# A change to a kernel

A Trainium2 kernel in raw Bass. Each change is traced through the code before it is run; then its result is given, and at the end why.

## The inputs

From the reference program:

~~~python
kernel_name = 'mk_conv_attn_hybrid_d4_conv_nhwc96_4543e3'
~~~

The reference program's inputs, by name, type and shape:

~~~text
x: float32 [4, 64, 64, 96]
L0_conv_in_proj_w: float32 [384, 96]
L0_conv_conv_w: float32 [192, 1, 3, 3]
L0_conv_conv_b: float32 [192]
L0_conv_x_proj_w: float32 [4, 38, 192]
L0_conv_dt_w: float32 [4, 192, 6]
L0_conv_dt_b: float32 [4, 192]
L0_conv_A_logs: float32 [768, 16]
L0_conv_Ds: float32 [768]
L0_conv_ln_w: float32 [192]
L0_conv_ln_b: float32 [192]
L0_conv_out_proj_w: float32 [96, 192]
L1_conv_in_proj_w: float32 [384, 96]
L1_conv_conv_w: float32 [192, 1, 3, 3]
L1_conv_conv_b: float32 [192]
L1_conv_x_proj_weight: float32 [4, 38, 192]
L1_conv_dt_projs_weight: float32 [4, 192, 6]
L1_conv_dt_projs_bias: float32 [4, 192]
L1_conv_A_logs: float32 [768, 16]
L1_conv_Ds: float32 [768]
L1_conv_ln_gamma: float32 [192]
L1_conv_ln_beta: float32 [192]
L1_conv_out_proj_w: float32 [96, 192]
L2_attn_Wqkv: float32 [96, 288]
L2_attn_bqkv: float32 [288]
L2_attn_Wff: float32 [96, 96]
L2_attn_bff: float32 [96]
L2_ffn_W1: float32 [384, 96]
L2_ffn_b1: float32 [384]
L2_ffn_W2: float32 [96, 384]
L2_ffn_b2: float32 [96]
L3_attn_Wqkv: float32 [96, 288]
L3_attn_bqkv: float32 [288]
L3_attn_Wff: float32 [96, 96]
L3_attn_bff: float32 [96]
L3_ffn_W1: float32 [384, 96]
L3_ffn_b1: float32 [384]
L3_ffn_W2: float32 [96, 384]
L3_ffn_b2: float32 [96]
~~~

## The kernel

This version passes the check below. Parts that the changes do not touch are left out, as marked.

~~~python
from contextlib import ExitStack
import concourse.bass as bass
from concourse import mybir
ALU = mybir.AluOpType
ACT = mybir.ActivationFunctionType
F32 = mybir.dt.float32
BF16 = mybir.dt.bfloat16
F16 = mybir.dt.float16
F8 = mybir.dt.float8e5
CH = 96
SIDE = 64
L = SIDE * SIDE
PAD = SIDE + 2
D = 2 * CH
NS = 16
RANK = 6
K = 4
TAPS = 9
HID = 4 * CH
HT = HID // 128
T = 1024
B = 512
NCH = L // T
STEPS = K * NCH
DB = 32
NQ = NS // 4
NG = 3
GT = 2 * NQ
NT = NG * GT
NP = NT // 2
TAIL = NCH - 1
RS, RH, RD, RP = 2, 3, 3, 4
C8 = L // B
ROWS = B // SIDE
XD = CH
XROWS = CH + RANK
YB, SLOT, PB, SB = 0, 1, 5, 6
UNITS = 4
MM = 2 * TAPS + 2
UEND = (TAPS - 1, TAPS, 2 * TAPS, 2 * TAPS + 1)
def scan_order(nb):
    assert nb % 2 == 0
    return [(b, l) for p in range(0, nb, 2) for l in range(2) for b in (p, p + 1)]
# ... lines 44 to 60 left out
    def __init__(self, bank, gate, attn, at):
        half = "p (h t) -> p h t"
        self.bank = bank
        self.zq = gate[0:CH, 0:1024].rearrange(half, h=2)
        self.ys = gate[0:CH, 1024:2048].rearrange(half, h=2)
        self.xa = attn[0:CH, 0:B]
        self.sq = attn[0:CH, B:2 * B]
        self.kvs = attn[:, 1024:1792].rearrange("p (t n) -> p t n", n=D)
        self.h16 = attn[:, 1024:1792].bitcast(F16).rearrange("p (m t) -> p m t", m=HT)
        self.hq = attn[:, at:at + 384].bitcast(F8).rearrange("p (m t) -> p m t", m=HT)
        self.xq = attn[0:CH, at + 384:at + 512].bitcast(F8)
        self.y16 = attn[0:CH, at + 512:at + 768].bitcast(F16)
class Job:
    def __init__(self, n, loaded, saved):
        self.pre, self.post, self.attn = n["pre"], n["post"], n["attn"]
        self.saves, self.outs, self.loads = n["saves"], n["outs"], n["loads"]
        self.loaded, self.saved = loaded, saved
# ... lines 78 to 104 left out
def image_block(l, k, c, size):
    return L - size * (c + 1) if l == 0 and k >= 2 else size * c
def to_scan(l, k, dst, src):
    if l == 0:
        d = dst if k < 2 else dst[:, ::-1]
        if k % 2 == 0:
            return [(d, src)]
        return [(d.rearrange("p (w h) -> p w h", h=SIDE), src.rearrange("p (h w) -> p w h", h=SIDE))]
    if k == 0:
        return [(dst, src)]
    s = 2 ** k
    d = dst.rearrange("p (hb wb hi wi) -> p hb wb hi wi", wb=SIDE // s, hi=s, wi=s)
    v = src.rearrange("p (hb hi wb wi) -> p hb wb hi wi", hi=s, wb=SIDE // s, wi=s)
    return [(d[:, n], v[:, n]) for n in range(T // SIDE // s)]
def to_image(l, k, dst, src):
    if l == 0:
        return [(dst if k < 2 else dst[:, ::-1], src)]
    if k == 0:
        return [(dst, src)]
    s = 2 ** k
    d = dst.rearrange("p (hb hi wb wi) -> p hb wb hi wi", hi=s, wb=SIDE // s, wi=s)
    v = src.rearrange("p (hb wb hi wi) -> p hb wb hi wi", wb=SIDE // s, hi=s, wi=s)
    return [(d[:, n], v[:, n]) for n in range(ROWS // s)]
def on_pool(n):
    return n % GT >= GT - 2
def others(n):
    return (GT - 2) * (n // GT) + min(n % GT, GT - 2)
def other(m):
    return GT * (m // (GT - 2)) + m % (GT - 2)
def carries(n):
    w, i = divmod(n, NT)
    k, c = divmod(w, NCH)
    return NT * (k * TAIL + min(c, TAIL)) + (i if c < TAIL else 0)
PRE_GN = 16
LEAD = 14
X_LEAD = 8
POST_EVERY = 39
SUMS = (1, 3, 0, 2, K)
SUM_AT = (0, 2, 4, 8, 10)
A1_EVERY, A2_EVERY, FF_EVERY = 9, 1, 12
LANES = 3
POST_LANES, A1_LANES, FF_LANES = 13, 4, 6
def late(w):
    return w % STEPS == 0 or w in (2, 3)
def prep_places(w):
    return (8, 11, 2, 21) if late(w) else (-10, -6, 4, 14)
HEAD = 4
HEAD_RATE = 4
HEAD_TICKS = PRE_GN + HEAD * MM // HEAD_RATE + 4
def conv_tick(m, overlapped):
    if overlapped:
        return m
    return m // HEAD_RATE if m < HEAD * MM else HEAD_TICKS - PRE_GN + m - HEAD * MM
def follow(*sides):
    for side in sides:
        yield from side
def build_program(nc, a, out):
# ... lines 162 to 164 left out
    NSC = len(order)
    W = NSC * STEPS
    def dram(name, shape):
        return nc.dram_tensor(name, shape, F32, kind="Internal").ap()
# ... lines 169 to 175 left out
    with ctx:
        def sb(name, shape, dt=F32):
            return ctx.enter_context(nc.sbuf_tensor(name, shape, dt))
        def sem(name):
            return ctx.enter_context(nc.semaphore(name))
        def after(e, s, n):
            if n > 0:
                e.wait_ge(s, n)
# ... lines 184 to 242 left out
        def flat(v):
            return v[:, :, :].rearrange("p r t -> p (r t)")
# ... lines 245 to 265 left out
        ps = ctx.enter_context(nc.psum_tensor("ps", [128, 8, B], F32))
        def slot(n):
            b = SLOT + 2 * (n % RS)
            return ps[:, b:b + 2, :].rearrange("p b t -> p (b t)")
        def lane(c, overlapped):
            return lanes[0 if overlapped else c % LANES]
        def through(m, c, overlapped):
            return m - min(c, 0 if overlapped else LANES - 1)
        def tn(c, overlapped):
            return tnl[c % 2] if overlapped else tnt[c]
        def sum_buffer(m, n, overlapped):
            if overlapped:
                i = n % 5
                r = i % 3
                return yk[r], yk_in[r], 32 * (m + 1 if r == 2 else 2 * m + i // 3 + 1)
            t, r = divmod(n, len(ykt))
            return ykt[r], ykt_in[r], 32 * (t + 1)
        def half(h, w):
            return 2 * (w % 2) + h
        def chunk(c):
            return xb[:, 1 + ROWS * c:1 + ROWS * (c + 1), 1:1 + SIDE]
        def rows(v):
            return v.rearrange("p (r w) -> p r w", w=SIDE)
# ... lines 289 to 339 left out
        before = jobs_of(order, plan)
        def beside(jobs, stages, overlapped):
            if overlapped:
                for _ in range(LEAD):
                    yield
            for kind, n in jobs:
                yield from stages[kind](n, overlapped)
        def run(side):
            for _ in side:
                pass
        def conv_ticks(overlapped):
            return conv_tick(C8 * MM - 1, overlapped) + 5
        def unit_tick(c, v, overlapped):
            return conv_tick(c * MM + UEND[v], overlapped)
        def post_lead(overlapped):
            return X_LEAD if overlapped else 0
        def post_every(overlapped):
            return POST_EVERY if overlapped else POST_LANES
        def a1_every(overlapped):
            return A1_EVERY if overlapped else A1_LANES
        def ff_every(overlapped):
            return FF_EVERY if overlapped else FF_LANES
        def post_ticks(overlapped):
            return post_every(overlapped) * (C8 - 1) + 39
        def a1_ticks(overlapped):
            return a1_every(overlapped) * (C8 - 1) + 12
        def ff_ticks(overlapped):
            return ff_every(overlapped) * (C8 - 1) + 18
        def landed(m, c, one, of_lane, size, overlapped):
            return (one, size * (m + 1)) if overlapped else (of_lane[c % LANES], size * (c // LANES + 1))
        def switches(j):
            return sum(order[n][1] != order[n - 1][1] for n in range(1, j + 1))
        def switched(j):
            return j > 0 and order[j][1] != order[j - 1][1]
        def x_lead(job, overlapped):
            return X_LEAD if job.loaded and overlapped else 0
# ... lines 376 to 378 left out
        def _(sp):
            n = 0
            def load(dst, src):
                nonlocal n
                sp.dma_start(dst, src).then_inc(w_in, 16)
                n += 1
# ... lines 385 to 412 left out
            def load_x(done, src):
                after(sp, cu_p, C8 * UNITS * done.pre)
                after(sp, x_out, 16 * done.saves)
                after(sp, o_out, 16 * done.outs)
                sp.wait_ge(set_g, 1)
                sp.dma_start(xb[:, 1:1 + SIDE, 1:1 + SIDE], rows(src)).then_inc(x_in, 16)
# ... lines 419 to 436 left out
            def post_load(j, n, overlapped):
                l = order[j][1]
                c, i = divmod(n, 5)
                m = C8 * before["post", j].post + c
                if not overlapped:
                    after(sp, yt_v, (n - len(ykt)) // 5 + 1)
                elif i == 2:
# ... lines 444 to 458 left out
            def post(j, overlapped):
# ... lines 460 to 463 left out
                after(sp, fy_a, C8 * done.attn)
                if not overlapped:
                    sp.wait_ge(scan_v, W * NT)
                    sp.wait_ge(red_p, W * NP)
# ... lines 468 to 472 left out
                for tick in range(post_ticks(overlapped)):
                    for c in range(C8):
# ... lines 475 to 478 left out
                        if overlapped and s in (12, 14, 31) and c + 1 < C8:
                            post_load(j, 5 * (c + 1) + (12, 14, 31).index(s), True)
                        if not overlapped and s == 12:
                            for n in range(5 * c + len(ykt), min(5 * (c + 1) + len(ykt), 5 * C8)):
                                post_load(j, n, False)
# ... lines 484 to 492 left out
            def attn(N, overlapped):
                b, l = divmod(N, 2)
                done = before["attn", N]
                M = C8 * N
# ... lines 497 to 540 left out
            def store_c(hf, w):
                sp.wait_ge(xd_a, 2 * w + hf + 1)
                sp.dma_start(bc_d[w % 2, :, B * hf:B * (hf + 1)], xdf[0:2 * NS, :]).then_inc(c_out, 16)
            def load_c(q, w):
                after(sp, prod_g, NT * (w - 1) + 2 * GT + 2 * q + 2)
                sp.wait_ge(c_out, 32 * (w + 1))
                sp.dma_start(crep[:, q, :], bc_d[w % 2, NS + 4 * q:NS + 4 * q + 4, :].partition_broadcast(DB)).then_inc(crep_in[q], 16)
            def load_b(w):
                after(sp, bup_g, 2 * NG * w)
                sp.wait_ge(c_out, 32 * (w + 1))
                sp.dma_start(brep[:, :], bc_d[w % 2, NS - 4:NS, :].partition_broadcast(DB)).then_inc(brep_in, 16)
            def load_group(g, w):
                G = NG * w + g
# ... lines 554 to 565 left out
            def store_y(g, w):
                s, k, c = w // STEPS, w % STEPS // NCH, w % NCH
                E = NG * w + g
                sp.wait_ge(ye_a, E + 1)
                for hf in range(2):
                    t0 = image_block(order[s][1], k, 2 * c + hf, B)
                    sp.dma_start(y_d[s, k][2 * DB * g:2 * DB * (g + 1), t0:t0 + B],
                                 yst[64 * hf:64 * (hf + 1), :]).then_inc(y_out, 16)
# ... lines 574 to 584 left out
            for w in range(W):
# ... lines 586 to 591 left out
                for i in range(NT):
                    if i == 0:
                        load_group(1, w)
                    if i == 1:
                        load_c(NQ - 1, w)
                        if w + 1 < W and late(w + 1):
                            load_u(w + 1)
                    if i == 6 and w + 2 < W and not late(w + 2):
                        load_u(w + 2)
                    if i == 4 and w:
# ... lines 602 to 625 left out
        def _(pe):
            pe.wait_ge(w_in, NWEIGHTS * 16)
            pe.wait_ge(set_v, SET_V)
            def side_banks(done):
                after(pe, ev_a, C8 * UNITS * done.pre)
                after(pe, px_v, C8 * done.post)
                after(pe, fy_a, C8 * done.attn)
            def pre(j, overlapped):
# ... lines 634 to 646 left out
                for tick in range(conv_ticks(overlapped)):
                    for m in range(C8 * MM):
# ... lines 649 to 653 left out
                        U = (C8 * done.pre + c) * UNITS + v
# ... lines 655 to 664 left out
                                           xb[:, c * ROWS + t // 3:c * ROWS + t // 3 + ROWS, t % 3:t % 3 + SIDE],
                                           start=(t == 0), stop=(t == TAPS - 1))
                        else:
                            mm = pe.matmul(bank, wz[:, l, h * CH:(h + 1) * CH], chunk(c), start=True, stop=True)
                        if t in (TAPS - 1, TAPS):
                            mm.then_inc(cu_p, 1)
                    yield
            def post(j, overlapped):
                b, l = order[j]
                done = before["post", j]
                for _ in range(post_lead(overlapped)):
                    yield
                side_banks(done)
                if not overlapped:
                    pe.wait_ge(scan_v, W * NT)
                for tick in range(post_ticks(overlapped)):
                    for c in range(C8):
                        s = tick - post_every(overlapped) * c
                        m = C8 * done.post + c
                        bank = lane(c, overlapped).bank
                        at = s - s % 2
                        h = s % 2
                        if overlapped and at in SUM_AT:
                            i = SUM_AT.index(at)
                            k = SUMS[i]
                            buf, arrived, n = sum_buffer(m, 5 * c + i, overlapped)
                            if h == 0:
                                pe.wait_ge(arrived, n)
                                if i == 0:
                                    after(pe, px_v, through(m, c, overlapped))
                            v = buf[:, h, :]
                            if l == 0 and k in (1, 3):
                                v = v.rearrange("p (w r) -> p r w", r=ROWS)
                            mm = pe.matmul(ps[0:CH, bank + h, :], eye[:, :] if k < K else dg[:, l, h, :], v,
                                           start=(i == 0), stop=(i == K))
                            if h == 1:
                                mm.then_inc(sm_p, 1)
                        if s in (15, 17):
                            h = (s - 15) // 2
                            if h == 0 and overlapped:
                                pe.wait_ge(ys_a, m + 1)
                            elif h == 0:
                                pe.wait_ge(yt_v, c + 1)
                                after(pe, px_v, through(m, c, overlapped))
                            pe.matmul(ps[0:CH, bank + h, :], cen[:, :], lane(c, overlapped).ys[:, h, :], start=True, stop=False)
                            mm = pe.matmul(ps[0:CH, bank + h, :], crs[:, :], lane(c, overlapped).ys[:, 1 - h, :], start=False, stop=True)
                            if h == 1:
                                mm.then_inc(ct_p, 1)
                        if s in (21, 22):
                            h = s - 21
                            if h == 0:
                                pe.wait_ge(xc_a, m + 1)
                            mm = pe.matmul(ps[0:CH, bank, :], o192[:, :], lane(c, overlapped).zq[:, h, :], start=(h == 0), stop=(h == 1))
                            if h == 1:
                                mm.then_inc(pv_p, 1)
                        if s in (35, 36):
                            h = s - 35
                            if h == 0:
                                pe.wait_ge(pg_g, m + 1)
                            mm = pe.matmul(ps[0:CH, bank + 1, :], wo[:, l, h, :], lane(c, overlapped).ys[:, h, :], start=(h == 0), stop=(h == 1))
                            if h == 1:
                                mm.then_inc(pj_p, 1)
                    yield
            def attn(N, overlapped):
                l = N % 2
                done = before["attn", N]
                M = C8 * N
                for _ in range(x_lead(done, overlapped)):
                    yield
                side_banks(done)
                for tick in range(a1_ticks(overlapped)):
                    for c in range(C8):
                        s, m = tick - a1_every(overlapped) * c, M + c
                        v = lane(c, overlapped)
                        if s == 0:
                            if done.loaded:
                                pe.wait_ge(x_in, 16 * (done.loads + 1))
                            elif l == 0:
                                pe.wait_ge(px_v, C8 * (done.post - 1) + c + 1)
                            else:
                                pe.wait_ge(fx_g, M - C8 + c + 1)
                            if overlapped:
                                after(pe, kv_a, 2 * m - 1)
                            else:
                                after(pe, kv_a, 2 * through(m, c, overlapped))
                            pe.matmul(ps[0:CH, v.bank, :], cen96[:, :], chunk(c), start=True, stop=True).then_inc(ac_p, 1)
                        if s == 2:
                            pe.wait_ge(as_a, m + 1)
                            after(pe, am_v, through(m, c, overlapped))
                            pe.matmul(ps[0:CH, v.bank + 1, :], o96[:, :], v.sq, start=True, stop=True).then_inc(av_p, 1)
                        if s in (6, 7):
                            r = s - 6
                            if r == 0:
                                pe.wait_ge(at_v, m + 1)
                            for t in range(2):
                                mm = pe.matmul(ps[:, v.bank + r, t * D:(t + 1) * D],
                                               tn(c, overlapped)[:, (2 * r + t) * 128:(2 * r + t + 1) * 128], wkv[:, l, :],
                                               start=(t == 0), stop=(t == 1), skip_group_check=True)
                            mm.then_inc(kv_p, 1)
                        if s == 9:
                            pe.wait_ge(kv_a, 2 * m + 2)
                            for t in range(4):
                                mm = pe.matmul(ps[0:CH, v.bank + 1, 0:CH], v.kvs[:, t, CH:D], v.kvs[:, t, 0:CH],
                                               start=(t == 0), stop=(t == 3))
                            mm.then_inc(am_p, 1)
                    yield
                yield
                pe.wait_ge(mid_v, 3 * N + 1)
                pe.matmul(ps[0:CH, SB, 0:CH], tbd, wff[:, l, :], start=True, stop=True).then_inc(mid_p, 1)
                yield
                pe.wait_ge(mid_v, 3 * N + 2)
                pe.matmul(ps[0:CH + 1, SB + 1, 0:CH], wq[:, l, :], mm_, start=True, stop=True).then_inc(mid_p, 1)
                yield
                yield
                for tick in range(A2_TICKS):
                    c = tick - 2
                    if 0 <= c < C8:
                        m = M + c
                        if c == 0:
                            pe.wait_ge(mid_v, 3 * N + 3)
                        if overlapped:
                            pe.wait_ge(t_in[c % 2], 16 * (m // 2 + 1))
                        after(pe, ao_v, m - 1)
                        pe.matmul(ps[0:CH, SB + c % 2, :], pp, tn(c, overlapped), start=True, stop=True).then_inc(ao_p, 1)
                    yield
                for tick in range(ff_ticks(overlapped)):
                    for c in range(C8):
                        s, m = tick - ff_every(overlapped) * c, M + c
                        v = lane(c, overlapped)
                        if s == 0:
                            pe.wait_ge(ao_v, M + C8)
                            after(pe, f1_a, HT * through(m, c, overlapped))
                            pe.matmul(ps[0:CH, v.bank, :], cen96[:, :], chunk(c), start=True, stop=True).then_inc(fc_p, 1)
                        if s == 2:
                            pe.wait_ge(fs_a, m + 1)
                            after(pe, fy_a, through(m, c, overlapped))
                            pe.matmul(ps[0:CH, v.bank + 1, :], o96[:, :], v.sq, start=True, stop=True).then_inc(fv_p, 1)
                        if s in (6, 7, 8):
                            r = s - 6
                            if r == 0:
                                pe.wait_ge(fq_v, m + 1)
                            if r == 2:
                                pe.wait_ge(f1_a, HT * m + 1)
                            pe.sem_inc(after_wait_p, 1)
                            pe.matmul(ps[:, v.bank + r % 2, :], w1q[:, l, r * 128:(r + 1) * 128], v.xq,
                                      start=True, stop=True).then_inc(f1_p, 1)
                        if s == 12:
                            pe.wait_ge(f_cast, m + 1)
                            pe.wait_ge(f1_a, HT * m + 2)
                            pe.sem_inc(after_wait_p, 1)
                            for r in range(HT):
                                mm = pe.matmul(ps[0:CH, v.bank + 1, :], w2q[:, l, r, :], v.hq[:, r, :],
                                               start=(r == 0), stop=(r == HT - 1))
                            mm.then_inc(f2_p, 1)
                    yield
            stages = {"pre": pre, "post": post, "attn": attn}
            def x_dbl(hf, w):
                s, k = w // STEPS, w % STEPS // NCH
                l = order[s][1]
                pe.wait_ge(ga_a, 2 * w + 2)
                after(pe, z_a, 4 * w + 2 * hf)
                for h in range(2):
                    mm = pe.matmul(ps[0:XROWS, PB, :], xp[:, l, h, k, :], us[:, half(h, w), B * hf:B * (hf + 1)],
                                   start=(h == 0), stop=(h == 1))
                mm.then_inc(xd_p, 1)
            def residue(r, hf, w):
                pe.wait_ge(s_a, 6 * w + 3 * hf + r + 1)
                pe.matmul(ps[0:CH, PB, :], neg[:, r, :], sbc[:, w % 2, B * hf:B * (hf + 1)],
                          start=False, stop=True, skip_group_check=True).then_inc(sub_p, 1)
            def steps(h, hf, w):
                s, k = w // STEPS, w % STEPS // NCH
                if h == 0:
                    pe.wait_ge(s_a, 6 * w + 3 * hf + 3)
                    pe.wait_ge(xd_a, 2 * w + hf + 1)
                else:
                    pe.wait_ge(z_a, 4 * w + 2 * hf + 1)
                pe.matmul(ps[0:CH, PB, :], dtw[:, order[s][1], k, h * CH:(h + 1) * CH], xdf[XD:XROWS, :],
                          start=True, stop=True, tile_position=(XD, 0)).then_inc(z_p, 1)
            def fill(n):
                w, i = divmod(n, NT)
                if i == 0:
                    pe.wait_ge(s_a, 6 * w + 6)
                after(pe, scan_v, n - RS + 1)
                for hf in range(2):
                    mm = pe.matmul(ps[:, SLOT + 2 * (n % RS) + hf, :], selb[:, i % GT // 2, :],
                                   sbc[:, w % 2, B * hf:B * (hf + 1)], start=True, stop=True)
                mm.then_inc(fill_p, 1)
            def reduce2(m):
                w, r = divmod(m, NP)
                g, q = divmod(r, NQ)
                pe.wait_ge(prod_g, 2 * m + 2)
                if q == 0:
                    after(pe, ye_a, NG * w + g)
                for hf in range(2):
                    for j in range(2):
                        strip = 2 * hf + j
                        mm = pe.matmul(ps[32 * strip:32 * strip + 32, YB, :], red[:, :],
                                       pr[:, (2 * m + j) % RP, B * hf:B * (hf + 1)], start=(q == 0), stop=(q == NQ - 1))
                mm.then_inc(red_p, 1)
            def prepare_at(place, w):
                if w < W:
                    _, first, apart, second = prep_places(w)
                    for hf, at in ((0, first), (1, second)):
                        if place == at:
                            x_dbl(hf, w)
                        for r in range(2):
                            if place == at + (1 + r) * apart:
                                residue(r, hf, w)
                        for h in range(2):
                            if place == at + (3 + h) * apart:
                                steps(h, hf, w)
            def prepare(w):
                for hf in range(2):
                    x_dbl(hf, w)
                    residue(0, hf, w)
                    residue(1, hf, w)
                    steps(0, hf, w)
                    steps(1, hf, w)
            head = beside(plan[0], stages, False)
            for _ in range(HEAD_TICKS):
                next(head)
            prepare(0)
            fill(0)
            for place in range(-10, 0):
                prepare_at(place, 1)
            for w in range(W):
                if w % STEPS == 0:
                    side = beside(plan[w // STEPS + 1], stages, True)
                    if w == 0:
                        side = follow(head, side)
                if w % STEPS == STEPS - 1:
                    run(side)
                for i in range(NT):
                    n = w * NT + i
                    if n + 1 < W * NT and not on_pool(n + 1):
                        fill(n + 1)
                    if i % 2 == 0 and n >= 4:
                        reduce2((n - 4) // 2)
                    for tick in (2 * i, 2 * i + 1):
                        prepare_at(tick, w + 1)
                        prepare_at(tick - 2 * NT, w + 2)
                        next(side, None)
            for m in range(W * NP - 2, W * NP):
                reduce2(m)
            run(beside(plan[NSC + 1], stages, False))
        @block.scalar
        def _(act):
            act.wait_ge(w_in, NWEIGHTS * 16)
            act.preload_act_table_set("natural_log_exp_and_others")
            act.activation(ac[:, :, :, :], ac[:, :, :, :], ACT.Exp).then_inc(set_a, 1)
            act.wait_ge(set_v, SET_V)
            def pre(j, overlapped):
                b, l = order[j]
                done = before["pre", j]
                N = done.pre
                for _ in range(x_lead(done, overlapped)):
                    yield
                for tick in range(PRE_GN):
                    if tick == 9:
                        act.wait_ge(gn_p, 2 * N + 2)
                        act.activation(rstd[:, :], ps[0:CH, SB + 1, 0:1], ACT.Ln, bias=eps[:, :]).then_inc(gn_a, 1)
                        act.wait_ge(gn_a, 2 * N + 1)
                        act.activation(rstd[:, :], rstd[:, :], ACT.Exp, scale=-0.5).then_inc(gn_a, 1)
                    if 11 <= tick < 15:
                        act.wait_ge(gn_v, 4 * N + 4)
                        if l == 1:
                            act.wait_ge(x_out, 16 * done.saves)
                        for c in (2 * (tick - 11), 2 * (tick - 11) + 1):
                            act.activation(chunk(c), chunk(c), ACT.Identity, scale=rstd[:, :], bias=nbias[:, :]).then_inc(nz_a, 1)
                    yield
                for tick in range(conv_ticks(overlapped)):
                    for c in range(C8):
                        n = C8 * N + c
                        for v in range(UNITS):
                            if tick == unit_tick(c, v, overlapped) + 1:
                                act.wait_ge(cu_p, n * UNITS + v + 1)
                                if v == 0:
                                    after(act, uz_out, 32 * n)
                                if v % 2 == 0:
                                    act.activation(cst[:, 0, v // 2, :], ps[0:CH, SB + 1, :], ACT.Identity,
                                                   bias=cb[:, l, v // 2:v // 2 + 1]).then_inc(ev_a, 1)
                                else:
                                    act.activation(cst[:, 1, v // 2, :], ps[0:CH, SB, :], ACT.Identity).then_inc(ev_a, 1)
                        if tick == unit_tick(c, 3, overlapped) + 2:
                            act.sem_inc(after_wait_a, 1)
                            act.preload_act_table(ACT.Silu)
                            act.wait_ge(ev_a, (n + 1) * UNITS)
                            act.activation(cst[:, :, :, :], cst[:, :, :, :], ACT.Silu).then_inc(silu_a, 1)
                            act.preload_act_table_set("natural_log_exp_and_others")
                    yield
            def post(j, overlapped):
                b, l = order[j]
                N = before["post", j].post
                for _ in range(post_lead(overlapped)):
                    yield
                for tick in range(post_ticks(overlapped)):
                    for c in range(C8):
                        s = tick - post_every(overlapped) * c
                        m = C8 * N + c
                        v = lane(c, overlapped)
                        if overlapped and s == 13:
                            act.wait_ge(sm_p, 5 * m + 5)
                            after(act, pj_p, through(m, c, overlapped))
                            act.activation(v.ys[:, :, :], ps[0:CH, v.bank:v.bank + 2, :], ACT.Identity).then_inc(ys_a, 1)
                        if s == 19:
                            act.wait_ge(ct_p, m + 1)
                            after(act, pg_g, through(m, c, overlapped))
                            act.activation(v.ys[:, :, :], ps[0:CH, v.bank:v.bank + 2, :], ACT.Identity)
                            act.activation(v.zq[:, :, :], ps[0:CH, v.bank:v.bank + 2, :], ACT.Square).then_inc(xc_a, 1)
                        if s == 24:
                            act.wait_ge(pv_p, m + 1)
                            act.activation(ps[0:CH, v.bank, :], ps[0:CH, v.bank, :], ACT.Ln, bias=eps[:, :]).then_inc(pr_a, 1)
                            act.wait_ge(pr_a, 2 * m + 1)
                            act.activation(ps[0:CH, v.bank, :], ps[0:CH, v.bank, :], ACT.Exp, scale=-0.5).then_inc(pr_a, 1)
                        if s == 28:
                            act.wait_ge(pt_v, m + 1)
                            for h in range(2):
                                ins = act.activation(v.ys[:, h, :], v.ys[:, h, :], ACT.Identity,
                                                     scale=lnw[:, l, h:h + 1], bias=lnb[:, l, h:h + 1])
                            ins.then_inc(pf_a, 1)
                    yield
            def attn(N, overlapped):
                l = N % 2
                done = before["attn", N]
                M = C8 * N
                for _ in range(x_lead(done, overlapped)):
                    yield
                for tick in range(a1_ticks(overlapped)):
                    for c in range(C8):
                        s, m = tick - a1_every(overlapped) * c, M + c
                        v = lane(c, overlapped)
                        if s == 1:
                            act.wait_ge(ac_p, m + 1)
                            after(act, at_v, through(m, c, overlapped))
                            after(act, av_p, through(m, c, overlapped))
                            act.activation(v.xa, ps[0:CH, v.bank, :], ACT.Identity)
                            act.activation(v.sq, ps[0:CH, v.bank, :], ACT.Square).then_inc(as_a, 1)
                        if s == 3:
                            act.wait_ge(av_p, m + 1)
                            act.activation(ps[0:CH, v.bank + 1, :], ps[0:CH, v.bank + 1, :], ACT.Ln, bias=eps[:, :]).then_inc(ar_a, 1)
                            act.wait_ge(ar_a, 2 * m + 1)
                            act.activation(ps[0:CH, v.bank + 1, :], ps[0:CH, v.bank + 1, :], ACT.Exp, scale=-0.5).then_inc(ar_a, 1)
                        if s in (7, 8):
                            r = s - 7
                            act.wait_ge(kv_p, 2 * m + r + 1)
                            after(act, am_p, through(m, c, overlapped))
                            act.activation(v.kvs[:, 2 * r:2 * r + 2, :], ps[:, v.bank + r, 0:2 * D].rearrange("p (t n) -> p t n", n=D),
                                           ACT.Identity).then_inc(kv_a, 1)
                    yield
# ... lines 1014 to 1051 left out
            def gather(h, w):
                s, k = w // STEPS, w % STEPS // NCH
                act.wait_ge(ust_in[h], 16 * (w + 1))
                G = NG * (w - 2) + 1 + h
                if G > 0:
                    act.wait_ge(du_in[G % 2], 32 * (G // 2 + 1))
                for dst, src in to_scan(order[s][1], k, us[:, half(h, w), :], ust[:, h, :]):
                    ins = act.activation(dst, src, ACT.Identity)
                ins.then_inc(ga_a, 1)
            def states_in(hf, w):
                act.wait_ge(xd_p, 2 * w + hf + 1)
                after(act, c_out, 32 * w + 16 * hf)
                after(act, z_p, 4 * w + 2 * hf)
                act.activation(xdf[:, :], ps[0:XROWS, PB, :], ACT.Identity).then_inc(xd_a, 1)
            def split(r, hf, w):
                if r:
                    act.wait_ge(sub_p, 4 * w + 2 * hf + r)
                else:
                    after(act, fill_p, others(NT * (w - 1)))
                act.activation(sbc[:, w % 2, B * hf:B * (hf + 1)], ps[0:CH, PB, :], ACT.Identity).then_inc(s_a, 1)
            def keep_z(h, hf, w):
                act.wait_ge(z_p, 4 * w + 2 * hf + h + 1)
                G = NG * (w - 2) + 1 + h
                if G > 0:
                    act.wait_ge(dt_in[G % 2], 32 * (G // 2 + 1))
                    act.wait_ge(du_g, 2 * (w - 2) + h + 1)
                act.activation(de[:, half(h, w), B * hf:B * (hf + 1)], ps[0:CH, PB, :], ACT.Identity).then_inc(z_a, 1)
            def softplus(w):
                s, k = w // STEPS, w % STEPS // NCH
                act.sem_inc(after_wait_a, 1)
                act.preload_act_table(ACT.Softplus)
                act.wait_ge(z_a, 4 * w + 4)
                for h in range(2):
                    v = de[:, half(h, w), :]
                    act.activation(v, v, ACT.Softplus, bias=dtb[:, order[s][1], k, h:h + 1]).then_inc(sp_a, 1)
                act.preload_act_table_set("natural_log_exp_and_others")
            def decay(n):
                w, i = divmod(n, NT)
                s, k = w // STEPS, w % STEPS // NCH
                G = n // GT
                if i % GT == 0:
                    act.wait_ge(dt_in[G % 2], 32 * (G // 2 + 1))
                if on_pool(n):
                    after(act, scan_v, n - RS + 1)
                    to = slot(n)
# ... lines 1097 to 1102 left out
            def keep(n):
                w, i = divmod(n, NT)
                if w % NCH < TAIL:
                    act.wait_ge(scan_v, n + 1)
                    act.activation(carry[:, i:i + 1], hs[:, n % RH, T - 1:T], ACT.Identity).then_inc(carry_a, 1)
            def collect(E):
                w, g = divmod(E, NG)
                s, k = w // STEPS, w % STEPS // NCH
                act.wait_ge(red_p, NP * w + NQ * (g + 1))
                after(act, y_out, 32 * E)
                for dst, src in to_image(order[s][1], k, yst[:, :], ps[:, YB, :]):
                    ins = act.activation(dst, src, ACT.Identity)
                ins.then_inc(ye_a, 1)
            def prepare_at(place, w):
                if w < W:
                    gathers, first, apart, second = prep_places(w)
                    late = apart // 2
                    if place in (gathers, gathers + 1):
                        gather(place - gathers, w)
                    for hf, at in ((0, first + late), (1, second + late)):
                        if place == at:
                            states_in(hf, w)
                        for r in range(3):
                            if place == at + r * apart:
                                split(r, hf, w)
                        for h in range(2):
                            if place == at + (3 + h) * apart:
                                keep_z(h, hf, w)
                    if place == 33:
                        softplus(w)
            def prepare(w):
                gather(0, w)
                gather(1, w)
                for hf in range(2):
                    states_in(hf, w)
                    for r in range(3):
                        split(r, hf, w)
                    keep_z(0, hf, w)
                    keep_z(1, hf, w)
                softplus(w)
# ... lines 1143 to 1150 left out
            for w in range(W):
# ... lines 1152 to 1157 left out
                for i in range(NT):
                    n = w * NT + i
                    if n:
                        keep(n - 1)
                    if on_pool(n + 1):
                        decay(n + 1)
                    if n + 2 < W * NT and not on_pool(n + 2):
                        decay(n + 2)
                    if i == 3 and w:
# ... lines 1167 to 1176 left out
        def _(dve):
# ... lines 1178 to 1195 left out
            dve.wait_ge(set_a, 1)
            dve.tensor_scalar(ac[:, :, :, :], ac[:, :, :, :], -1.0, None, ALU.mult).then_inc(set_v, 1)
            dve.wait_ge(set_v, SET_V - 1)
            dve.wait_ge(set_g, SET_G)
            dve.memset(sd[CH:CH + 1, 2048:3072], 1.0).then_inc(set_v, 1)
            def pre(j, overlapped):
                b, l = order[j]
                done = before["pre", j]
                N = done.pre
                for _ in range(x_lead(done, overlapped)):
                    yield
                for tick in range(PRE_GN):
                    if 1 <= tick < 5:
                        if done.loaded:
                            dve.wait_ge(x_in, 16 * (done.loads + 1))
                        else:
                            dve.wait_ge(px_v, C8 * done.post)
                        for c in (2 * (tick - 1), 2 * (tick - 1) + 1):
                            ins = dve.bn_stats(st[:, c, :], chunk(c))
                        ins.then_inc(st_v, 1)
                    if tick == 5:
                        dve.wait_ge(st_v, 4 * (N + 1))
                        dve.sem_inc(after_wait_v, 1)
                        dve.bn_aggr(mv[:, :], st[:, :, :]).then_inc(gn_v, 1)
                    if tick == 7:
                        dve.wait_ge(gn_p, 2 * N + 1)
                        dve.wait_ge(gn_v, 4 * N + 1)
                        dve.tensor_tensor(gd[:, :], mv[:, 0:1], ps[0:CH, SB, 0:1], ALU.subtract).then_inc(gn_v, 1)
                        dve.wait_ge(gn_v, 4 * N + 2)
                        dve.scalar_tensor_tensor(g2[:, :], gd[:, :], gd[:, 0:1], mv[:, 1:2], ALU.mult, ALU.add).then_inc(gn_v, 1)
                    if tick == 10:
                        dve.wait_ge(gn_a, 2 * N + 2)
                        if switched(j):
                            dve.wait_ge(tap_in, 16 * switches(j))
                            dve.tensor_tensor(tap, tap, wx[:, l, :].unsqueeze(1).to_broadcast([CH, TAPS, D]),
                                              ALU.mult).then_inc(tap_v, 1)
                        dve.scalar_tensor_tensor(nbias[:, :], ps[0:CH, SB, 0:1], -1.0, rstd[:, :],
                                                 ALU.mult, ALU.mult).then_inc(gn_v, 1)
                    yield
                for _ in range(conv_ticks(overlapped)):
                    yield
            def post(j, overlapped):
                N = before["post", j].post
                for _ in range(post_lead(overlapped)):
                    yield
                for tick in range(post_ticks(overlapped)):
                    for c in range(C8):
                        s = tick - post_every(overlapped) * c
                        m = C8 * N + c
                        v = lane(c, overlapped)
                        if not overlapped and s == 11:
                            buf = []
                            for n in range(5):
                                b, arrived, count = sum_buffer(m, 5 * c + n, overlapped)
                                dve.wait_ge(arrived, count)
                                buf.append(b)
                            dve.tensor_tensor(buf[0], buf[0], buf[1], ALU.add).then_inc(ya_v, 1)
                            dve.tensor_tensor(buf[2], buf[2], buf[3], ALU.add).then_inc(ya_v, 1)
                            dve.wait_ge(ya_v, 3 * c + 2)
                            for h in range(2):
                                ins = dve.scalar_tensor_tensor(buf[4][:, h, :], buf[4][:, h, :], dsum[:, order[j][1], h:h + 1],
                                                               buf[2][:, h, :], ALU.mult, ALU.add)
                            ins.then_inc(ya_v, 1)
                            dve.wait_ge(ya_v, 3 * c + 3)
                            after(dve, pj_p, through(m, c, overlapped))
                            dve.tensor_tensor(v.ys, buf[0], buf[4], ALU.add).then_inc(yt_v, 1)
                        if s == 26:
                            dve.wait_ge(pr_a, 2 * m + 2)
                            dve.wait_ge(xc_a, m + 1)
                            for h in range(2):
                                ins = dve.tensor_tensor(v.ys[:, h, :], v.ys[:, h, :], ps[0:CH, v.bank, :], ALU.mult)
                            ins.then_inc(pt_v, 1)
                        if s == 38:
                            dve.wait_ge(pj_p, m + 1)
                            dve.wait_ge(x_in, 16 * (before["post", j].loads + 1))
                            dve.tensor_tensor(chunk(c), chunk(c), rows(ps[0:CH, v.bank + 1, :]), ALU.add).then_inc(px_v, 1)
                    yield
            def attn(N, overlapped):
                l = N % 2
                done = before["attn", N]
                M = C8 * N
                for _ in range(x_lead(done, overlapped)):
                    yield
                if not overlapped and l == 0:
                    dve.wait_ge(exp_a, W * NT)
                    dve.memset(dtr[CH:CH + 1, :, :], 1.0)
                for tick in range(a1_ticks(overlapped)):
                    for c in range(C8):
                        s, m = tick - a1_every(overlapped) * c, M + c
                        v = lane(c, overlapped)
                        if s == 5:
                            dve.wait_ge(ar_a, 2 * m + 2)
                            if overlapped:
                                after(dve, t_out[c % 2], 16 * (m // 2))
                                after(dve, kv_p, 2 * (m - 1))
                            if c < 2:
                                after(dve, ao_p, M)
                            dve.tensor_tensor(tn(c, overlapped)[0:CH, :], v.xa, ps[0:CH, v.bank + 1, :], ALU.mult).then_inc(at_v, 1)
                        if s == 11:
                            dve.wait_ge(am_p, m + 1)
                            if c == 0:
                                after(dve, mid_v, 3 * N)
                                dve.tensor_copy(macc, ps[0:CH, v.bank + 1, 0:CH]).then_inc(am_v, 1)
                            else:
                                dve.wait_ge(am_v, m)
                                dve.tensor_tensor(macc, macc, ps[0:CH, v.bank + 1, 0:CH], ALU.add).then_inc(am_v, 1)
                    yield
                dve.wait_ge(am_v, M + C8)
                dve.tensor_tensor(tbd, macc, mask[:, :], ALU.mult).then_inc(mid_v, 1)
                yield
                dve.wait_ge(mid_p, 2 * N + 1)
                dve.tensor_copy(mm_, ps[0:CH, SB, 0:CH]).then_inc(mid_v, 1)
                yield
                dve.wait_ge(mid_p, 2 * N + 2)
                dve.tensor_copy(pp, ps[0:CH + 1, SB + 1, 0:CH]).then_inc(mid_v, 1)
                yield
                yield
                for tick in range(A2_TICKS):
                    c = tick - 3
                    if 0 <= c < C8:
                        m = M + c
                        dve.wait_ge(ao_p, m + 1)
                        dve.scalar_tensor_tensor(chunk(c), rows(ps[0:CH, SB + c % 2, :]), bff[:, l:l + 1], chunk(c),
                                                 ALU.add, ALU.add).then_inc(ao_v, 1)
                    yield
                for tick in range(ff_ticks(overlapped)):
                    for c in range(C8):
                        s, m = tick - ff_every(overlapped) * c, M + c
                        v = lane(c, overlapped)
                        if s == 5:
                            dve.wait_ge(fr_a, 2 * m + 2)
                            after(dve, f1_p, HT * through(m, c, overlapped))
                            dve.sem_inc(after_wait_v, 1)
                            dve.tensor_tensor(v.xq, v.xa, ps[0:CH, v.bank + 1, :], ALU.mult, saturate=False).then_inc(fq_v, 1)
                        if not overlapped and s in (8, 9, 10):
                            r = s - 8
                            dve.wait_ge(f1_a, HT * m + r + 1)
                            dve.tensor_scalar(v.h16[:, r, :], v.h16[:, r, :], b1q[:, l, r:r + 1], 0.0,
                                              ALU.add, ALU.max).then_inc(f_relu, 1)
                        if not overlapped and s == 11:
                            dve.wait_ge(f_relu, HT * (m + 1))
                            after(dve, f2_p, through(m, c, overlapped))
                            dve.tensor_copy(v.hq, v.h16, saturate=False).then_inc(f_cast, 1)
                        if not overlapped and s == 14:
                            dve.wait_ge(fy_a, m + 1)
                            dve.tensor_scalar(v.y16, v.y16, b2q[:, l:l + 1], None, ALU.add).then_inc(f_bias, 1)
                    yield
            stages = {"pre": pre, "post": post, "attn": attn}
            def inp(n):
                i, G = n % NT, n // GT
                if i % GT == 0:
                    dve.wait_ge(du_in[G % 2], 32 * (G // 2 + 1))
                dve.wait_ge(fill_p, others(n) + 1)
                dve.tensor_tensor(slot(n), slot(n), dur[:, 2 * (G % 2) + i % 2, :], ALU.mult).then_inc(bu_v, 1)
            def states(n):
                w, i = divmod(n, NT)
                dve.wait_ge(exp_a, n + 1)
                after(dve, prod_g, n - RH + 1)
                after(dve, carry_a, carries(n - RH + 1) if n >= RH else 0)
                init = carry[:, i:i + 1] if w % NCH else zero[:, 0:1]
                if on_pool(n):
                    G = n // GT
                    dve.wait_ge(bup_g, 2 * G + 2 - i % 2)
                    dve.tensor_tensor_scan(hs[:, n % RH, :], slot(n), bup[:, :] if i % 2 else dur[:, 2 * (G % 2), :], init,
                                           ALU.mult, ALU.add).then_inc(scan_v, 1)
                else:
                    dve.wait_ge(bu_v, others(n) + 1)
                    dve.tensor_tensor_scan(hs[:, n % RH, :], dec[:, others(n) % RD, :], slot(n), init,
                                           ALU.mult, ALU.add).then_inc(scan_v, 1)
            head = beside(plan[0], stages, False)
            for _ in range(HEAD_TICKS):
                next(head)
            for w in range(W):
                if w % STEPS == 0:
                    side = beside(plan[w // STEPS + 1], stages, True)
                    if w == 0:
                        side = follow(head, side)
                if w % STEPS == STEPS - 1:
                    run(side)
                for i in range(NT):
                    if not on_pool(i):
                        inp(w * NT + i)
                    next(side, None)
                    states(w * NT + i)
                    next(side, None)
            run(beside(plan[NSC + 1], stages, False))
        @block.gpsimd
        def _(pool):
            pool.memset(xb[:, :, :], 0.0).then_inc(set_g, 1)
            pool.memset(eps[:, :], 1e-5)
            pool.memset(zero[:, :], 0.0).then_inc(set_g, 1)
            pool.wait_ge(set_v, SET_V)
            def pre(j, overlapped):
                for _ in range(x_lead(before["pre", j], overlapped) + PRE_GN + conv_ticks(overlapped)):
                    yield
            def post(j, overlapped):
                N = before["post", j].post
                for _ in range(post_lead(overlapped)):
                    yield
                for tick in range(post_ticks(overlapped)):
                    for c in range(C8):
                        if tick - post_every(overlapped) * c == 29:
                            m = C8 * N + c
                            v = lane(c, overlapped)
                            pool.wait_ge(pf_a, m + 1)
                            pool.wait_ge(*landed(m, c, zq_in, zqt_in, 32, overlapped))
                            pool.tensor_tensor(v.ys[:, :, :], v.ys[:, :, :], v.zq[:, :, :], ALU.mult).then_inc(pg_g, 1)
                    yield
            def attn(N, overlapped):
                l = N % 2
                done = before["attn", N]
                M = C8 * N
                for _ in range(x_lead(done, overlapped)):
                    yield
                for _ in range(a1_ticks(overlapped) + 4 + A2_TICKS):
                    yield
                for tick in range(ff_ticks(overlapped)):
                    for c in range(C8):
                        if tick - ff_every(overlapped) * c == 15:
                            pool.wait_ge(f_bias, M + c + 1)
                            pool.tensor_tensor(chunk(c), chunk(c), rows(lane(c, overlapped).y16), ALU.add).then_inc(fx_g, 1)
                    yield
            stages = {"pre": pre, "post": post, "attn": attn}
            def delta_u(h, w):
                pool.wait_ge(sp_a, 2 * w + h + 1)
                pool.wait_ge(xd_p, 2 * w + 2)
                v = us[:, half(h, w), :]
                pool.tensor_tensor(v, v, de[:, half(h, w), :], ALU.mult).then_inc(du_g, 1)
            def product(n):
                w, i = divmod(n, NT)
                q = i % GT // 2
                pool.wait_ge(scan_v, n + 1)
                if i < GT and i % 2 == 0:
                    pool.wait_ge(crep_in[q], 16 * (w + 1))
                after(pool, red_p, (n - RP) // 2 + 1 if n >= RP else 0)
                pool.tensor_tensor(pr[:, n % RP, :], hs[:, n % RH, :], crep[:, q, :], ALU.mult).then_inc(prod_g, 1)
# ... lines 1432 to 1467 left out
NWEIGHTS = 2 * 12 - 1 + 2 * 8 + 11
SET_V, SET_G = 5, 2
# ... lines 1470 to 1473 left out
    def halves(v):
        return np.moveaxis(v.reshape(v.shape[:-1] + (2, CH)), -1, 0)
# ... lines 1476 to 1522 left out
def kernel(**inputs):
    import numpy as np
    import concourse.bacc as bacc
    from concourse.bass_utils import run_bass_kernel_spmd
    arrays = {"in_" + k: v for k, v in {**layouts(inputs), **constants()}.items()}
    nc = bacc.Bacc("TRN2", target_bir_lowering=False, num_devices=1)
    aps = {k[3:]: nc.dram_tensor(k, v.shape, mybir.dt.from_np(v.dtype), kind="ExternalInput").ap()
           for k, v in arrays.items()}
    out = nc.dram_tensor("out", arrays["in_x"].shape, F32, kind="ExternalOutput").ap()
    build_program(nc, aps, out)
    got = run_bass_kernel_spmd(nc, [arrays], core_ids=[0]).results[0]["out"]
    return np.ascontiguousarray(got.reshape(-1, CH, SIDE, SIDE).transpose(0, 2, 3, 1))
~~~

## The check

Each version is built for the chip and then run in the instruction-level simulator with its race detector on. The run must end, and the outputs must be finite and agree with the reference within bounds. A version can fail by a data race, a semaphore race, a deadlock, NaN or inf, wrong values, a read of memory that it has not written, or a refusal by the build. The simulator fills memory that was never written with NaN and refuses most reads of bytes that still belong to an earlier tile. The race detector takes semaphore waits and drains, with what follows from them, as order. Queue order serves between TensorE's matmuls and transposes, except in the row-tile case below; on another engine it does not order a compute instruction's write after an earlier compute instruction's read, whatever the distance. It also counts as data races, when nothing orders them, two engines on one PSUM bank and 32-partition quadrant, reads included; two matmuls from different row tiles of one tiling mode into one bank and quadrant; and two Pool instructions in which different Q7 cores both read or both write the same 16 partitions, the cores being counted from each operand's start partition. A wait on an engine's compute instruction covers its earlier compute instructions. Most reads of SBUF or PSUM bytes last written under another tensor's name are refused, padding included.

## Change 1, to the kernel above

~~~diff
--- before.py
+++ after.py
@@ -772,9 +772,9 @@
                 pe.wait_ge(mid_v, 3 * N + 1)
                 pe.matmul(ps[0:CH, SB, 0:CH], tbd, wff[:, l, :], start=True, stop=True).then_inc(mid_p, 1)
                 yield
+                yield
                 pe.wait_ge(mid_v, 3 * N + 2)
                 pe.matmul(ps[0:CH + 1, SB + 1, 0:CH], wq[:, l, :], mm_, start=True, stop=True).then_inc(mid_p, 1)
-                yield
                 yield
                 for tick in range(A2_TICKS):
                     c = tick - 2
@@ -896,10 +896,12 @@
                     run(side)
                 for i in range(NT):
                     n = w * NT + i
-                    if n + 1 < W * NT and not on_pool(n + 1):
+                    if n + 1 < W * NT and not on_pool(n) and not on_pool(n + 1):
                         fill(n + 1)
                     if i % 2 == 0 and n >= 4:
                         reduce2((n - 4) // 2)
+                    if n + 2 < W * NT and on_pool(n) and on_pool(n + 1):
+                        fill(n + 2)
                     for tick in (2 * i, 2 * i + 1):
                         prepare_at(tick, w + 1)
                         prepare_at(tick - 2 * NT, w + 2)
@@ -1303,13 +1305,13 @@
                 dve.wait_ge(am_v, M + C8)
                 dve.tensor_tensor(tbd, macc, mask[:, :], ALU.mult).then_inc(mid_v, 1)
                 yield
+                yield
                 dve.wait_ge(mid_p, 2 * N + 1)
                 dve.tensor_copy(mm_, ps[0:CH, SB, 0:CH]).then_inc(mid_v, 1)
                 yield
+                yield
                 dve.wait_ge(mid_p, 2 * N + 2)
                 dve.tensor_copy(pp, ps[0:CH + 1, SB + 1, 0:CH]).then_inc(mid_v, 1)
-                yield
-                yield
                 for tick in range(A2_TICKS):
                     c = tick - 3
                     if 0 <= c < C8:
~~~

### Trace

1. Hunks in order.
 - PE `attn`, middle: the `mid_v >= 3N+2` matmul (bank SB+1, `mm_`, `mid_p`) moves one yield later.
 - PE main loop: the first `fill` of each group of GT=8 moves from iteration n%8==7 to n%8==6, after `reduce2`. It touches `slot(n+2)`, `sbc`, `fill_p`, `scan_v`, `s_a`.
 - DVE `attn`, middle: the `mm_` copy (reads SB) moves one yield later and the `pp` copy (reads SB+1) two yields later; `mid_p` and `mid_v` are involved.

2. Yield counts between the a1 loop and the A2 loop. PE before: 1+1+2=4; after: 1+2+1=4. DVE before: 1+1+2=4; after: 2+2=4. Pool keeps `a1_ticks(overlapped) + 4 + A2_TICKS`. The printed generators stay aligned.

3. Middle chain, ticks counted from the end of a1: DVE `tbd` at 0, PE first matmul at 1, DVE `mm_` at 2, PE second matmul at 3, DVE `pp` at 4, first A2 matmul at 6, first A2 DVE read at 7. Before the change the pairs PE 1/DVE 1 and PE 2/DVE 2 shared a tick; now each wait points to a strictly earlier tick.

4. Is SB or SB+1 touched by two engines at once? The SB matmul is followed by the DVE copy behind `mid_p >= 2N+1`. SB+1 is read behind `mid_p >= 2N+2`. A2's c=0 matmul into SB waits `mid_v >= 3N+3`, which covers both copies; c=1 on SB+1 follows that wait on PE. Rewriting `mm_` for the next N waits `mid_p`, whose count covers the previous matmuls. The chain closes on semaphores alone.

5. Which fills are issued? `fill(0)` comes first. n=0..4 give fill(1..5). n=5: on_pool(6), none. n=6: both 6 and 7 are on Pool, so fill(8). n=7: neither condition holds. n=8: fill(9). n=22: fill(24). For the last window n+2 = W*NT is excluded. Each non-Pool index appears once and in order, so `inp(8)` waiting `others(8)+1 = 7` meets the seventh fill.

6. Is slot reuse safe for fill(8)? RS=2, so slot 0 (banks 1 and 2), last used by decay(6) and states(6). `after(pe, scan_v, n - RS + 1)` gives scan_v >= 7, which is states(6) finished, and that scan waited `exp_a >= 7`. decay(7) and states(7) use banks 3 and 4. No shared bank remains.

7. Does fill(24(w+1)) read finished `sbc`? It waits `s_a >= 6(w+1)+6`. The last split is at place 14+2+8=24, or 21+1+4=26 when late, and its PE residue is at 22 or 25. PE blocks before tick 44, so all is issued. Split(0) for w+2, at tick 44 on ACT, writes the other `sbc` half behind `fill_p >= others(24(w+1))`. That threshold is the fills through i=21, issued at iteration 20.

8. Can PE deadlock? At n=6 PE has issued side ticks up to 11 and now waits for states(6), which DVE issues after its side tick 12. A DVE wait at tick 12 on PE tick 12 would hang. The old middle had exactly such same-tick pairs; step 3 removes them. Other printed DVE waits: `am_p` at s=11 from PE s=9; `pj_p` at 38 from 36; `ao_p` one tick later than PE; `kv_p` and `f1_p` from earlier chunks. Through ACT: `ar_a` at 5 from ACT 3, which needs PE 2; `pr_a` at 26 from ACT 24, which needs PE 22; conv evacuation is at unit tick +1. `gn_p` at DVE tick 7 comes from PE lines in `pre` that are left out.

9. Does states(n) need other PE work? It waits `prod_g >= n-2`; product(n-3) waits for a reduction. For n=30 that is `red_p >= 12`, i.e. reduce2(11), while reduce2(13) is already issued ahead of fill(32). decay(n) is in ACT iteration n-1 and waits `scan_v >= n-1`. Collect at i=3 depends on reduce2 at i=2. `bup_g` comes from `input_on_pool`, left out; the change leaves its code alone.

10. PE prepare places against ACT: ACT trails each PE place by apart//2 >= 1, and PE residues trail ACT splits, so ACT ticks before 2n need only earlier PE ticks. At w%16==15 every engine runs the side to its end first; fill(24w) still precedes `run(side)` on PE, as at i=23 before.

11. Weighing: the riskiest new access is fill(n+2) into the slot of states(n), closed by `scan_v >= n+1`; its liveness is closed by the staggered middle ticks. What remains is same-tick waits in left-out lines. The forecast is that the version passes.

Verdict before the run: it passes the check (chance of passing: 89 in 100).

### Result

The version passed the check. It also gave the right result on a Trainium2 chip.

## Why change 1 passed

A near version deadlocked:

~~~text
DeadlockException: Deadlock detected!
simulate(): machine quiescent with 42 timeline(s) still parked — deadlock:
  core 0 I-33025: parked on SemWait { wait: SyncWait { sync_type: semaphore, id: 127, ant_name: Some("scan_v"), wait_mode: sem_ge_imm, wait_value: Some(2991), wait_reg: None }, receive_overhead_ns: 29 }
  core 0 I-56652: parked on SemWait { wait: SyncWait { sync_type: semaphore, id: 127, ant_name: Some("scan_v"), wait_mode: sem_ge_imm, wait_value: Some(2991), wait_reg: None }, receive_overhead_ns: 8 }
[cut]
~~~

From that version to this one:

~~~diff
--- before.py
+++ after.py
@@ -773,7 +773,7 @@
                 pe.matmul(ps[0:CH, SB, 0:CH], tbd, wff[:, l, :], start=True, stop=True).then_inc(mid_p, 1)
                 yield
+                yield
                 pe.wait_ge(mid_v, 3 * N + 2)
                 pe.matmul(ps[0:CH + 1, SB + 1, 0:CH], wq[:, l, :], mm_, start=True, stop=True).then_inc(mid_p, 1)
-                yield
                 yield
                 for tick in range(A2_TICKS):
@@ -1306,11 +1306,11 @@
                 dve.tensor_tensor(tbd, macc, mask[:, :], ALU.mult).then_inc(mid_v, 1)
                 yield
+                yield
                 dve.wait_ge(mid_p, 2 * N + 1)
                 dve.tensor_copy(mm_, ps[0:CH, SB, 0:CH]).then_inc(mid_v, 1)
                 yield
+                yield
                 dve.wait_ge(mid_p, 2 * N + 2)
                 dve.tensor_copy(pp, ps[0:CH + 1, SB + 1, 0:CH]).then_inc(mid_v, 1)
-                yield
-                yield
                 for tick in range(A2_TICKS):
                     c = tick - 3
~~~

The riskiest spot is the earlier `fill(n + 2)`. It waits `after(pe, scan_v, n - RS + 1)` with RS=2, so issued at iteration n it needs `states(n)`, while PE has issued side ticks only up to 2i-1 (here i counts iterations from the first one that steps this side, across windows). DVE runs the first side tick of the iteration, 2i, before `states`. A DVE wait at tick 2i on a PE matmul of the same tick therefore closes a cycle. This rule comes from the code's in-order streams.

In the near version the middle of `attn` had such pairs: from the end of a1, both PE matmuls and both DVE copies stood at ticks 1 and 2. The extra yields put the PE matmuls at 1 and 3 and the copies at 2 and 4, so `dve.wait_ge(mid_p, 2 * N + 1)` and `dve.wait_ge(mid_p, 2 * N + 2)` look back one tick. Totals stay four on both engines.

The message fits: `scan_v` 2991 is the wait of `fill(2992)`, 2992 = 24·124 + 16, issued at iteration 2990, i=14, where both n and n+1 are Pool indices. `product(2990)` and `keep(2990)` wait for the same value, so which two are I-33025 and I-56652 is not named; PE's fill is likely one. In the original order the fill came at 2991, after PE's ticks of 2990, which protected the same-tick pairs.

The trace in hindsight. The forecast was right. Step 8 decided it, with step 3: "A DVE wait at tick 12 on PE tick 12 would hang", and the staggered middle removes such pairs. 

Left-out lines carry parts of steps 8, 9 and 10. The `gn_p` increments of PE `pre` and `bup_g` were marked as open, but the place of `collect` "at i=3" and "every engine runs the side to its end first" were stated without a mark; the printed lines show the latter for PE and DVE only. The pass settles all of these for this schedule, including the `gn_p` doubt and the remaining same-tick waits in lines left out.

To carry over. When a slot-filling instruction with a wait is moved ahead of side work that two engines interleave in step, list every same-tick wait of the consumer on the moving engine. Each that the consumer meets before the instruction the new wait needs must point to a tick already issued before the new blocking wait.
